# A change to a kernel

A Trainium2 kernel in raw Bass. Each change is traced through the code before it is run; then its result is given, and at the end why.

## The inputs

From the reference program:

~~~python
kernel_name = 'mk_macaron_d1_jaxref_r8_b2c473'
_drawn_inputs = setup_inputs
def setup_inputs(seed: int=0):
    np.random.seed(seed)
    _w = jnp.asarray
    def _L0_attn_setup():
        import jax, jax.numpy as jnp
        import numpy as np
        HIDDEN = 512
        HEAD_DIM = 128
        N_Q_HEADS = 32
        N_KV_HEADS = 8
        SLIDING_WINDOW = 128
        ROPE_THETA = 10000.0
        BATCH, SEQ = (1, 256)
        def _rope(t, pos):
            d = t.shape[-1]
            half = d // 2
            inv_freq = ROPE_THETA ** (-jnp.arange(half, dtype=jnp.float32) / half)
            ang = pos[:, None].astype(jnp.float32) * inv_freq[None, :]
            cos = jnp.cos(ang)[None, :, None, :]
            sin = jnp.sin(ang)[None, :, None, :]
            t1, t2 = (t[..., :half], t[..., half:])
            return jnp.concatenate([t1 * cos - t2 * sin, t1 * sin + t2 * cos], axis=-1)
        key = jax.random.key(seed)
        ks = jax.random.split(key, 5)
        w_scale = HIDDEN ** (-0.5)
        return {'x': jax.random.normal(ks[0], (BATCH, SEQ, HIDDEN), jnp.float32), 'wq': jax.random.normal(ks[1], (HIDDEN, N_Q_HEADS * HEAD_DIM), jnp.float32) * w_scale, 'wk': jax.random.normal(ks[2], (HIDDEN, N_KV_HEADS * HEAD_DIM), jnp.float32) * w_scale, 'wv': jax.random.normal(ks[3], (HIDDEN, N_KV_HEADS * HEAD_DIM), jnp.float32) * w_scale, 'wo': jax.random.normal(ks[4], (N_Q_HEADS * HEAD_DIM, HIDDEN), jnp.float32) * w_scale}
    _L0_attn_in = _L0_attn_setup()
    def _L0_ffn_setup():
        import jax, jax.numpy as jnp
        import numpy as np
        B, S, D, O, E, R = (2, 512, 512, 512, 8, 16)
        TOP_K = 2
        SCALING = 32.0 / 16.0
        key = jax.random.key(seed)
        k = jax.random.split(key, 6)
        x = jax.random.normal(k[0], (B, S, D), dtype=jnp.float32)
        W_base = jax.random.normal(k[1], (O, D), dtype=jnp.float32) * 0.02
        b_base = jax.random.normal(k[2], (O,), dtype=jnp.float32) * 0.02
        W_router = jax.random.normal(k[3], (E, D), dtype=jnp.float32) * 0.01
        lora_A = jax.random.normal(k[4], (E, R, D), dtype=jnp.float32) * (1.0 / np.sqrt(D))
        lora_B = jax.random.normal(k[5], (E, O, R), dtype=jnp.float32) * 0.02
        return {'x': x, 'W_base': W_base, 'b_base': b_base, 'W_router': W_router, 'lora_A': lora_A, 'lora_B': lora_B}
    _L0_ffn_in = _L0_ffn_setup()
    _d = {'L0_attn_x': _L0_attn_in['x'], 'L0_attn_wq': _L0_attn_in['wq'], 'L0_attn_wk': _L0_attn_in['wk'], 'L0_attn_wv': _L0_attn_in['wv'], 'L0_attn_wo': _L0_attn_in['wo'], 'L0_ffn_W_base': _L0_ffn_in['W_base'], 'L0_ffn_b_base': _L0_ffn_in['b_base'], 'L0_ffn_W_router': _L0_ffn_in['W_router'], 'L0_ffn_lora_A': _L0_ffn_in['lora_A'], 'L0_ffn_lora_B': _L0_ffn_in['lora_B']}
    _x0 = _d['L0_attn_x']
    _d['L0_attn_x'] = jax.random.normal(jax.random.fold_in(jax.random.key(seed), 1), (4, 256, 512), dtype=_x0.dtype)
    del _x0
    return _d
def setup_inputs(seed=0):
    import zlib
    import numpy as np
    out = dict(_drawn_inputs(seed))
    spreads = {}
    factors = {}
    for name, (base, spread) in spreads.items():
        noise = np.random.default_rng([zlib.crc32(name.encode()), seed]).standard_normal(out[name].shape)
        drawn = base * np.exp(spread * noise) if base else spread * noise
        out[name] = jnp.asarray(drawn.astype(out[name].dtype))
    for name, factor in factors.items():
        out[name] = (out[name] * factor).astype(out[name].dtype)
    return out
~~~

## The kernel

This version passes the check below. Parts that the changes do not touch are left out, as marked.

~~~python
from contextlib import ExitStack
import numpy as np
import concourse.bass as bass
import concourse.mybir as mybir
from concourse.alu_op_type import AluOpType as ALU
F32 = mybir.dt.float32
F32R = mybir.dt.float32r
I32 = mybir.dt.int32
ACT = mybir.ActivationFunctionType
P = 128
BATCH, SEQ, HID = 4, 256, 512
TOK = BATCH * SEQ
NT = TOK // P
KT = HID // P
HEADS, KV, DH = 32, 8, 128
G = HEADS // KV
WINDOW = 128
EXPERTS, RANK, OUT = 8, 16, 512
ER = EXPERTS * RANK
ARW = ER + EXPERTS
EPS = 1e-5
SCALE = DH ** -0.5
THETA = 10000.0
HALF = 512
HT = HALF // P
FAR = 3.0e38
FMAX = 3.4e38
RSQRT_MAGIC = 1597463007.0
NEWTON = 3
WARM = 7
RING = 5
SLOTS = 8
CHUNKS = (9,) * SLOTS
FIRST = [sum(CHUNKS[:s]) for s in range(SLOTS + 1)]
ENDS = {s: m for m in range(6) for s in range(SLOTS) if FIRST[s] < 12 * (m + 1) <= FIRST[s + 1]}
PASSES = ((0, 0), (0, 1), (1, 0))
assert WINDOW == P and SEQ == 2 * P and OUT == HID and G * DH == HID
def constants():
    ident = np.eye(P, dtype=np.float32)
    i, j = np.arange(P)[:, None], np.arange(P)[None, :]
    causal, past = j <= i, j > i
    mask = np.where(np.concatenate([causal, past, causal], axis=1), 0.0, FAR).astype(np.float32)
    side = np.stack([~causal.T, causal.T], axis=1).astype(np.float32)
    half = DH // 2
    inv = np.power(np.float32(THETA), -np.arange(half, dtype=np.float32) / np.float32(half)).astype(np.float32)
    ang = (inv[:, None] * np.arange(SEQ, dtype=np.float32)[None, :]).astype(np.float32)
    cos, sin = np.cos(ang).astype(np.float32), np.sin(ang).astype(np.float32)
    cos = np.concatenate([cos, cos], axis=0)
    sin = np.concatenate([-sin, sin], axis=0)
    neg = np.float32(-SCALE)
    rope = np.stack([cos, sin, neg * cos, neg * sin], axis=1).astype(np.float32)
    return ident, mask, np.ascontiguousarray(side), np.ascontiguousarray(rope)
def macaron(nc, x_in, wq, wk, wv, wo, w_base, b_base, w_router, lora_a, lora_b, ident_in, mask_in, side_in, rope_in, out):
    ctx = ExitStack()
    with ctx:
        def sb(name, shape, dt=F32):
            return ctx.enter_context(nc.sbuf_tensor(name, shape, dt))
        def sem(name):
            return ctx.enter_context(nc.semaphore(name))
        x = sb("x", [P, NT, HID])
        xnT = [sb(f"xnT_{s}", [P, KT, TOK], F32R) for s in ("hi", "lo")]
        ident = sb("ident", [P, P])
        mask = sb("mask", [P, 3 * P])
        rope = sb("rope", [P, 4, SEQ])
# ... lines 65 to 109 left out
        wb_keep = [nc.dram_tensor(f"wb_keep_{s}", [P, KT, OUT], F32, kind="Internal").ap() for s in ("hi", "lo")]
        bank = [ctx.enter_context(nc.psum_tensor(f"bank{i}", [P, 512], F32)) for i in range(8)]
        A, S, T, O, C = bank[0:2], bank[2:4], bank[4], bank[5:7], bank[7]
        OUTB = [[[bank[4], bank[5]], [bank[6], bank[7]]], [[bank[0], bank[1]], [bank[6], bank[7]]]]
        def ht_bank(f, pr):
            if f == 0:
                return bank[2] if pr == NT // 2 - 1 else bank[0]
            return bank[4] if pr else bank[3]
        def xt_bank(ln, t):
            if ln == 1 and 4 <= t < 6:
                return S[t % 2]
            if ln == 1 and t >= 6 or ln == 2 and t >= 2:
                return bank[4 + t % 2]
            return A[t % 2]
        def xn_buf(ln, t):
            if ln == 1:
                return (prob, sm)[t % 2][:, :, P:3 * P]
            return swap[:, t % 2, :].rearrange("p (a n) -> p a n", a=2)
        ident_landed, tables_landed = sem("ident_landed"), sem("tables_landed")
        x_landed = [sem(f"x_landed{i}") for i in range(NT // 2)]
# ... lines 130 to 144 left out
        conv_hi, conv_lo = sem("w_hi_done"), sem("w_lo_done")
        a_done, a_free = sem("proj_done"), sem("proj_bank_read")
        vcopy_done, vdiff_done, vt_done = sem("vT_copied"), sem("vT_diff"), sem("v_transposed")
        swap_done, t2_done, sum_done = sem("swap_done"), sem("sin_done"), sem("rope_sum_done")
# ... lines 149 to 156 left out
        def wait(eng, s, n):
            if not isinstance(n, int) or n > 0:
                eng.wait_ge(s, n)
        def v_half(t, i):
            return t.rearrange("p (b i n) -> p b i n", b=2, i=2)[:, :, i, :]
        def wk_pos(g):
            return 10 * g
        def wq_pos(g, i):
            return 10 * g + 1 + i
        def wv_pos(g):
            return 10 * g + 5
        def wo_pos(g, i):
            return 10 * g + 6 + i
        def wk_lo(g):
            return 10 * g + 1
        def wq_lo(g, i):
            return 10 * g + 2 + i
        def wv_lo(g):
            return 10 * g + 6
        def wo_lo(g, i):
            return 10 * g + 7 + i
        def rstd_steps(engine, then, t0, t1):
            vr, y, a, b = var[:, t0:t1], rstd[:, t0:t1], nt1[:, t0:t1], nt2[:, t0:t1]
            then(engine.tensor_scalar(vr, mv[:, t0:t1, 1], EPS, None, ALU.add))
            then(engine.tensor_scalar(y.bitcast(I32), vr.bitcast(I32), -0.5, RSQRT_MAGIC, ALU.mult, ALU.add))
            for _ in range(NEWTON):
                then(engine.tensor_tensor(a, y, y, ALU.mult))
                if engine is nc.vector:
                    then(engine.scalar_tensor_tensor(b, a, -0.5, vr, ALU.mult, ALU.mult))
                    then(engine.scalar_tensor_tensor(y, b, 1.5, y, ALU.add, ALU.mult))
                else:
                    then(engine.tensor_tensor(b, a, vr, ALU.mult))
                    then(engine.tensor_scalar(b, b, -0.5, 1.5, ALU.mult, ALU.add))
# ... lines 190 to 192 left out
        def _(sp):
# ... lines 194 to 205 left out
            def piece(slot, src):
                sp.dma_start(raw[:, slot, :] if len(src.shape) == 2 else
                             raw[:, slot, :].rearrange("p (t n) -> p t n", t=KT), src).then_inc(raw_landed[slot], 16)
            def wk_src(w, g):
                return w[:, bass.ds(g * DH, DH)].rearrange("(t p) n -> p t n", p=P)
            def wq_src(g, i):
                return wq[i * P:(i + 1) * P, bass.ds(g * (G * DH), G * DH)]
            def group(g, last):
                order = [("o", i) for i in range(G)]
                if not last:
                    order += [("k", 0)] + [("q", i) for i in range(KT)] + [("v", 0)]
                for kind, i in order:
                    if kind == "k":
                        sp.wait_ge(conv_lo, wv_lo(g))
                        off, src = 4, wk_src(wk, g + 1)
                    elif kind == "o":
                        sp.wait_ge(conv_lo, wq_lo(g, i))
                        off, src = i, wo[bass.ds(g * (G * DH) + i * DH, DH), :]
                    elif kind == "q":
                        sp.wait_ge(conv_lo, wo_lo(g, i))
                        off, src = 5 + i, wq_src(g + 1, i)
                    else:
                        sp.wait_ge(conv_lo, wk_lo(g + 1))
                        off, src = 9, wk_src(wv, g + 1)
                    piece((6 + off) % RING, src)
# ... lines 231 to 243 left out
            sp.wait_ge(kept, 32)
            sp.wait_ge(s_done, SLOTS * (2 * KV - 1))
            for s in range(2):
                sp.dma_start(wb[s].bitcast(F32), wb_keep[s]).then_inc(refetched, 16)
# ... lines 248 to 253 left out
        def _(pool):
# ... lines 255 to 258 left out
            def bias(f, t):
                if f == 0 and t == 0:
                    pool.wait_ge(prep_hi, 8)
                pool.wait_ge(xn_done, NT * 2 * f + t + 1)
                nc.gpsimd.tensor_tensor(x[:, t, :], x[:, t, :], half_bias[:, :], ALU.add).then_inc(biased, 1)
            steps = [0]
            def then(ins):
                steps[0] += 1
                ins.then_inc(pool_step, 1)
                pool.wait_ge(pool_step, steps[0])
            def norm_rstd(ln, t0, t1):
                pool.wait_ge(aggr, NT * ln + t1)
                then(nc.gpsimd.tensor_scalar(shift[:, t0:t1], mv[:, t0:t1, 0], -1.0, None, ALU.mult))
                rstd_steps(nc.gpsimd, then, t0, t1)
                nc.gpsimd.tensor_tensor(shift[:, t0:t1], shift[:, t0:t1], rstd[:, t0:t1], ALU.mult).then_inc(rstd_done, 1)
            def split_lo(n, slot, hi, lo):
                pool.wait_ge(conv_hi, n + 1)
                src = raw[:, slot, :]
                if len(hi.shape) == 3:
                    src = src.rearrange("p (t n) -> p t n", t=KT)
                nc.gpsimd.tensor_tensor(lo, src, hi.bitcast(F32), ALU.subtract).then_inc(conv_lo, 1)
            def rope_sin(j, m):
                r = 5 * j + m
                w = swap[:, m % 2, :].rearrange("p (b s) -> p b s", b=2)
                tab = rope[:, 1 if m == 0 else 3, :].unsqueeze(1).broadcast_to([P, 2, SEQ])
                pool.wait_ge(swap_done, r + 1)
                nc.gpsimd.tensor_tensor(w, w, tab, ALU.mult).then_inc(t2_done, 1)
            def p_part(u, s):
                pool.wait_ge(ptlo_done, u + 1)
                pool.sem_inc(mask_turn, 1)
                h = s % G
                nc.gpsimd.affine_select(pT_both[:, :, 2, h, :], pT_both[:, :, 1, h, :].bitcast(F32),
                                        pattern=[[0, 2], [1, P]], compare_op=ALU.is_ge, fill=zero,
                                        base=0, channel_multiplier=-1).then_inc(parted, 1)
            def rope_lo(j, m, par):
                r = 5 * j + m
                hi = k[0][:, par, :] if m == 0 else q[0][:, par, m - 1, :]
                lo = k[1][:, par, :] if m == 0 else q[1][:, par, m - 1, :]
                pool.wait_ge(qhi_done, r + 1)
                nc.gpsimd.tensor_tensor(lo, rot[:, m % 2, :], hi.bitcast(F32), ALU.subtract).then_inc(qlo_done, 1)
            def weights(g, hf, s, last):
                if hf == 0 and s == 4:
                    for i in range(G):
                        split_lo(wo_pos(g, i), (6 + i) % RING, wo_s[0][:, i, :], wo_s[1][:, i, :])
                if hf == 0 and s == 5 and not last:
                    split_lo(wk_pos(g + 1), (6 + 4) % RING, wk_s[0][:, :, :], wk_s[1][:, :, :])
                if (hf, s) in ((0, 7), (1, 0)) and not last:
                    for i in ((0, 1) if hf == 0 else (2, 3)):
                        split_lo(wq_pos(g + 1, i), (6 + 5 + i) % RING, wq_s[0][:, i, :], wq_s[1][:, i, :])
                if hf == 1 and s == 2 and not last:
                    split_lo(wv_pos(g + 1), (6 + 9) % RING, wv_s[0][:, :, :], wv_s[1][:, :, :])
            def group(g, first, last):
                for hf in range(2):
                    for s in range(SLOTS):
                        split, m = (ENDS.get(c) if not (last and hf == 1) else None for c in (s - 1, s))
                        if m is not None and m < 5:
                            rope_sin(2 * g + hf + 1, m)
                        if last and hf == 1 and s in (1, 5):
                            norm_rstd(2, s // 2, s // 2 + 2)
                        if not (first and hf == 0 and s == 0):
                            p_part(16 * g + 8 * hf + s - 1, s - 1)
                        if split is not None and split < 5:
                            rope_lo(2 * g + hf + 1, split, 1 - hf)
                        weights(g, hf, s, last)
            norm_rstd(0, 2, 4)
            bias(0, 0)
            bias(0, 1)
            norm_rstd(0, 4, NT)
            bias(0, 2)
            bias(0, 3)
            split_lo(0, 0, wk_s[0][:, :, :], wk_s[1][:, :, :])
            norm_rstd(1, 0, 2)
            for i in range(KT - 1):
                split_lo(1 + i, (1 + i) % RING, wq_s[0][:, i, :], wq_s[1][:, i, :])
            norm_rstd(1, 2, 4)
            bias(0, 4)
            bias(0, 5)
            split_lo(KT, KT % RING, wq_s[0][:, KT - 1, :], wq_s[1][:, KT - 1, :])
            bias(0, 6)
            bias(0, 7)
            norm_rstd(1, 4, 6)
            split_lo(5, 0, wv_s[0][:, :, :], wv_s[1][:, :, :])
            for m in range(6):
                if m < 5:
                    rope_sin(0, m)
                if m:
                    rope_lo(0, m - 1, 0)
            group(0, True, False)
            with pool.Fori(1, KV - 1) as g:
                group(g, False, False)
            group(KV - 1, False, True)
            p_part(16 * KV - 1, SLOTS - 1)
            for t in range(NT):
                bias(1, t)
        @block.scalar
        def _(act):
# ... lines 355 to 358 left out
            def prepare_router():
                act.wait_ge(prep_tr, 1)
                nc.scalar.activation(ar[0][:, :, 0:ER], bank[2][:, :].rearrange("p (t n) -> p t n", t=KT),
                                     ACT.Copy).then_inc(prep_hi, 1)
                act.wait_ge(prep_tr, 2)
                nc.scalar.activation(ar[0][:, :, ER:ARW], bank[3][:, 0:KT * EXPERTS].rearrange("p (t n) -> p t n", t=KT),
                                     ACT.Copy).then_inc(prep_hi, 1)
            def prepare_dense(lo, hi):
                for d in range(lo, hi):
                    act.wait_ge(prep_tr, 3 + d)
                    nc.scalar.activation(wb[0][:, d, :], bank[4 + d][:, :], ACT.Copy).then_inc(prep_hi, 1)
            def prepare_lora_b():
                act.wait_ge(prep_tr, 7)
                nc.scalar.activation(lb[0][:, :], bank[6][:, :], ACT.Copy).then_inc(prep_hi, 1)
                act.wait_ge(prep_tr, 8)
                nc.scalar.activation(half_bias[:, :], bank[7][:, :], ACT.Copy, scale=0.5).then_inc(prep_hi, 1)
            def x_hi(ln, t):
                i = NT * ln + t
                act.wait_ge(tr_done, i + 1)
                nc.scalar.activation(xnT[0][:, :, t * P:(t + 1) * P],
                                     xt_bank(ln, t)[:, :].rearrange("p (c n) -> p c n", c=KT), ACT.Copy).then_inc(xhi_done, 1)
            def xn(ln, t):
                i = NT * ln + t
                wait(act, tr_done, i - 1)
                nc.scalar.activation(xn_buf(ln, t), x[:, t, :].rearrange("p (a n) -> p a n", a=2), ACT.Identity,
                                     bias=shift[:, t:t + 1], scale=rstd[:, t:t + 1]).then_inc(xn_done, 1)
            def ht_hi(f, pr):
                p = 4 * f + pr
                act.wait_ge(ht_done, p + 1)
                wait(act, out_done, NT * f + 2 * (pr - 1))
                nc.scalar.activation(oT[0][:, pr % 2, 0, 0:2, :], ht_bank(f, pr)[:, 0:2 * P].rearrange("p (i n) -> p i n", i=2),
                                     ACT.Copy).then_inc(hthi_done, 1)
            def router_copy(f, pr):
                p = 4 * f + pr
                act.wait_ge(ar_done, p + 1)
                for i in range(2):
                    last = nc.scalar.activation(ar_part[:, i, :], S[i][:, ARW:2 * ARW], ACT.Copy)
                last.then_inc(ar_copied, 1)
            def router_exp(f, pr):
                p = 4 * f + pr
                act.wait_ge(esub_done, p + 1)
                if p == 0:
                    act.wait_ge(preset, 3)
                nc.scalar.activation(ebuf[:, pr % 2, :, 0:EXPERTS], esub[:, :, :], ACT.Exp).then_inc(e_done, 1)
            def split_hi(n, slot, count, dst):
                act.wait_ge(raw_landed[slot], 16 * count)
                src = raw[:, slot, :]
                if len(dst.shape) == 3:
                    src = src.rearrange("p (t n) -> p t n", t=KT)
                nc.scalar.activation(dst, src, ACT.Copy).then_inc(conv_hi, 1)
            def weights(g, hf, s, last, part):
                def count(off):
                    return 2 * g + (6 + off) // RING + 1
                if hf == 0 and s == 4:
                    for i in part:
                        wait(act, c_done, 8 * g)
                        split_hi(wo_pos(g, i), (6 + i) % RING, count(i), wo_s[0][:, i, :])
                if hf == 0 and s == 5 and part[0] and not last:
                    act.wait_ge(a_done, 6 * (2 * g + 1) + 1)
                    split_hi(wk_pos(g + 1), (6 + 4) % RING, count(4), wk_s[0][:, :, :])
                if hf == 0 and s == 7 and not last:
                    for i in part:
                        act.wait_ge(a_done, 6 * (2 * g + 1) + 5)
                        split_hi(wq_pos(g + 1, i), (11 + i) % RING, count(5 + i), wq_s[0][:, i, :])
                if hf == 1 and s == 2 and part[0] and not last:
                    act.wait_ge(a_done, 6 * (2 * g + 1) + 6)
                    split_hi(wv_pos(g + 1), 15 % RING, count(9), wv_s[0][:, :, :])
            def rope_swap(j, m):
                r = 5 * j + m
                act.wait_ge(a_done, 6 * j + m + 1)
                wait(act, sum_done, {0: r, 1: r - 2}.get(m, r - 1))
                half = DH // 2
                for a, b in ((0, half), (half, 0)):
                    last = nc.scalar.activation(swap[a:a + half, m % 2, :], A[m % 2][b:b + half, :], ACT.Copy)
                    last.then_inc(swap_done, 1) if a else None
            def rope_hi(j, m, par):
                r = 5 * j + m
                hi = k[0][:, par, :] if m == 0 else q[0][:, par, m - 1, :]
                act.wait_ge(sum_done, r + 1)
                wait(act, s_done, SLOTS * (j - 1))
                nc.scalar.activation(hi, rot[:, m % 2, :], ACT.Copy).then_inc(qhi_done, 1)
            def v_copy(j):
                act.wait_ge(a_done, 6 * j + 6)
                act.wait_ge(sum_done, 5 * j + 4)
                nc.scalar.activation(v_half(swap[:, 1, :], 0), v_half(A[1][:, :], 0), ACT.Copy).then_inc(vcopy_done, 1)
            def v_hi(j, par):
                act.wait_ge(vt_done, j + 1)
                wait(act, pv_done, 4 * (j - 1))
                nc.scalar.activation(v[0][:, par, :, :], A[1][:, :].rearrange("p (t n) -> p t n", t=HT),
                                     ACT.Copy).then_inc(vhi_done, 1)
            def softmax_exp(u, s):
                act.wait_ge(min_done, u + 1)
                for i, (lo, hi) in enumerate(((0, P), (P, 2 * P))):
                    src = S[s % 2][:, 2 * P:3 * P] if i else sm[:, s % 2, 0:P]
                    last = nc.scalar.activation(S[s % 2][:, lo:hi], src, ACT.Exp,
                                                bias=nmax[:, s % 2, i:i + 1], scale=-1.0,
                                                accum_out=rsum[:, s % 2, i:i + 1])
                last.then_inc(exp_done, 1)
            def p_hi(u, s, beta):
                act.wait_ge(t_done, u + 1)
                wait(act, pv_done, 2 * beta)
                nc.scalar.activation(pT[0][:, 0:2, s % G, :], T[:, 0:2 * P].rearrange("p (c n) -> p c n", c=2),
                                     ACT.Copy).then_inc(pthi_done, 1)
            def o_hi(beta, par):
                for i in range(2):
                    act.wait_ge(pv_done, 2 * beta + i + 1)
                    wait(act, c_done, 2 * (beta - 1))
                    nc.scalar.activation(oT[0][:, par, i, :, :], O[i][:, :].rearrange("p (h n) -> p h n", h=G),
                                         ACT.Copy).then_inc(othi_done, 1)
            def group(g, first, last):
                for hf in range(2):
                    for s in range(SLOTS):
                        u, beta, b = 16 * g + 8 * hf + s, 4 * g + 2 * hf + s // G, s // G
                        start = first and hf == 0
                        softmax_exp(u, s)
                        if s == 0:
                            v_hi(2 * g + hf, hf)
                        weights(g, hf, s, last, (0, 1))
                        split, m = (ENDS.get(c) if not (last and hf == 1) else None for c in (s - 1, s))
                        if m == 5:
                            v_copy(2 * g + hf + 1)
                        elif m is not None:
                            rope_swap(2 * g + hf + 1, m)
                        if not (start and s == 0):
                            p_hi(u - 1, s - 1, beta - (s % G == 0))
                        if last and hf == 1 and s == 2:
                            act.wait_ge(sum_done, 5 * 2 * KV)
                            act.wait_ge(vt_done, 2 * KV)
                            act.wait_ge(rstd_done, 6)
                            xn(2, 0)
                            xn(2, 1)
                        if last and hf == 1 and s == 3:
                            x_hi(2, 0)
                            x_hi(2, 1)
                        if last and hf == 1 and s == 7:
                            act.wait_ge(rstd_done, 7)
                            xn(2, 2)
                            xn(2, 3)
                        if s % G == 1 and not (start and b == 0):
                            o_hi(beta - 1, (b + 1) % 2)
                        if split is not None and split < 5:
                            rope_hi(2 * g + hf + 1, split, 1 - hf)
                        weights(g, hf, s, last, (2, 3))
            act.wait_ge(warm_ready, 1)
            nc.scalar.activation(rsum[:, 0, 0:1], sm[:, 0, 0:1], ACT.Exp)
            prepare_router()
            prepare_dense(0, KT // 2)
            x_hi(0, 0)
            x_hi(0, 1)
            prepare_dense(KT // 2, KT)
            router_copy(0, 0)
            act.wait_ge(rstd_done, 1)
            act.wait_ge(xn_done, 2)
            xn(0, 2)
            router_exp(0, 0)
            xn(0, 3)
            x_hi(0, 2)
            x_hi(0, 3)
            prepare_lora_b()
            ht_hi(0, 0)
            router_copy(0, 1)
            router_exp(0, 1)
            act.wait_ge(rstd_done, 2)
            xn(0, 4)
            xn(0, 5)
            split_hi(0, 0, 1, wk_s[0][:, :, :])
            x_hi(0, 4)
            x_hi(0, 5)
            ht_hi(0, 1)
            router_copy(0, 2)
            xn(0, 6)
# ... lines 530 to 553 left out
            act.wait_ge(kept, 32)
            rope_swap(0, 0)
            x_hi(1, 4)
            x_hi(1, 5)
            act.wait_ge(shift_done, 1)
            xn(1, 6)
            xn(1, 7)
            rope_swap(0, 1)
            rope_hi(0, 0, 0)
            rope_swap(0, 2)
            rope_hi(0, 1, 0)
            x_hi(1, 6)
            x_hi(1, 7)
            rope_swap(0, 3)
            rope_hi(0, 2, 0)
            rope_swap(0, 4)
            rope_hi(0, 3, 0)
            v_copy(0)
            rope_hi(0, 4, 0)
            group(0, True, False)
            with act.Fori(1, KV - 1) as g:
                group(g, False, False)
            group(KV - 1, False, True)
            p_hi(16 * KV - 1, SLOTS - 1, 4 * KV - 1)
            o_hi(4 * KV - 1, 1)
            router_copy(1, 0)
# ... lines 580 to 595 left out
        def _(dve):
            steps = [0]
            def then(ins):
                steps[0] += 1
                ins.then_inc(step, 1)
                dve.wait_ge(step, steps[0])
            def norm_stats(ln, t):
                if ln == 0 and t % 2 == 0:
                    dve.wait_ge(x_landed[t // 2], 16)
                elif ln == 1:
                    dve.wait_ge(x_out, t + 1)
                elif ln == 2:
                    dve.wait_ge(x_added, 8 * (KV - 1) + t + 1)
                then(nc.vector.bn_stats(stats[:, t, :], x[:, t, :]))
                nc.vector.bn_aggr(mv[:, t, :], stats[:, t, :]).then_inc(aggr, 1)
            def norm_rstd(ln, t0, t1):
                dve.wait_ge(aggr, NT * ln + t1)
                rstd_steps(nc.vector, then, t0, t1)
                if ln:
                    nc.vector.scalar_tensor_tensor(shift[:, t0:t1], mv[:, t0:t1, 0], -1.0, rstd[:, t0:t1],
                                                   ALU.mult, ALU.mult).then_inc(shift_done, 1)
            def norm(ln, t0, t1):
                for t in range(t0, t1):
                    norm_stats(ln, t)
                norm_rstd(ln, t0, t1)
            def xn(ln, t):
                nc.vector.tensor_scalar(xn_buf(ln, t), x[:, t, :].rearrange("p (a n) -> p a n", a=2), mv[:, t, 0:1], rstd[:, t:t + 1],
                                        ALU.subtract, ALU.mult).then_inc(xn_done, 1)
            def x_lo(ln, t):
                i = NT * ln + t
                dve.wait_ge(xhi_done, i + 1)
                c = slice(t * P, (t + 1) * P)
                nc.vector.tensor_tensor(xnT[1][:, :, c], xt_bank(ln, t)[:, :].rearrange("p (c n) -> p c n", c=KT),
                                        xnT[0][:, :, c].bitcast(F32), ALU.subtract).then_inc(xlo_done, 1)
# ... lines 630 to 665 left out
            def ht_lo(f, pr):
                p = 4 * f + pr
                dve.wait_ge(hthi_done, p + 1)
                nc.vector.tensor_tensor(oT[1][:, pr % 2, 0, 0:2, :], ht_bank(f, pr)[:, 0:2 * P].rearrange("p (i n) -> p i n", i=2),
                                        oT[0][:, pr % 2, 0, 0:2, :].bitcast(F32), ALU.subtract).then_inc(htlo_done, 1)
            def ffn_out(f, pr):
                for i in range(2):
                    t = 2 * pr + i
                    dve.wait_ge(out_done, NT * f + t + 1)
                    dve.wait_ge(biased, NT * f + t + 1)
                    nc.vector.scalar_tensor_tensor(x[:, t, :], OUTB[f][pr % 2][i][:, :], 0.5, x[:, t, :],
                                                   ALU.mult, ALU.add).then_inc(x_out, 1)
# ... lines 678 to 684 left out
            def prepare_dense():
                for d in range(KT):
                    dve.wait_ge(prep_hi, 3 + d)
                    nc.vector.tensor_tensor(wb[1][:, d, :], bank[4 + d][:, :], wb[0][:, d, :].bitcast(F32),
                                            ALU.subtract).then_inc(prep_lo, 1)
            def prepare_lora_b():
                dve.wait_ge(prep_hi, 7)
                nc.vector.tensor_tensor(lb[1][:, :], bank[6][:, :], lb[0][:, :].bitcast(F32),
                                        ALU.subtract).then_inc(prep_lo, 1)
            def rope_cos(j, m):
                r = 5 * j + m
                dve.wait_ge(swap_done, r + 1)
                wait(dve, qlo_done, {0: r, 1: r - 2}.get(m, r - 1))
                nc.vector.tensor_tensor(rot[:, m % 2, :].rearrange("p (b s) -> p b s", b=2),
                                        A[m % 2][:, :].rearrange("p (b s) -> p b s", b=2),
                                        rope[:, 0 if m == 0 else 2, :].unsqueeze(1).broadcast_to([P, 2, SEQ]),
                                        ALU.mult).then_inc(a_free, 1)
            def rope_sum(j, m):
                r = 5 * j + m
                dve.wait_ge(t2_done, r + 1)
                dve.wait_ge(a_free, 6 * j + m + 1)
                nc.vector.tensor_tensor(rot[:, m % 2, :], rot[:, m % 2, :], swap[:, m % 2, :],
                                        ALU.add).then_inc(sum_done, 1)
            def v_diff(j):
                dve.wait_ge(vcopy_done, j + 1)
                nc.vector.tensor_tensor(v_half(swap[:, 1, :], 1), v_half(A[1][:, :], 1), v_half(swap[:, 1, :], 0),
                                        ALU.subtract).then_inc(vdiff_done, 1)
            def v_lo(j, par):
                dve.wait_ge(vhi_done, j + 1)
                nc.vector.tensor_tensor(v[1][:, par, :, :], A[1][:, :].rearrange("p (t n) -> p t n", t=HT),
                                        v[0][:, par, :, :].bitcast(F32), ALU.subtract).then_inc(a_free, 1)
            def softmax_min(u, s):
                dve.wait_ge(s_done, u + 1)
                wait(dve, exp_done, u - 1)
                sc = S[s % 2]
                nc.vector.tensor_tensor(sm[:, s % 2, 0:P], sc[:, P:2 * P], mask[:, 0:P], ALU.add).then_inc(part_done, 1)
                nc.vector.copy_predicated(sc[:, 2 * P:3 * P], mask[:, P:2 * P].bitcast(I32), sc[:, 3 * P:4 * P]).then_inc(part_done, 1)
                dve.wait_ge(part_done, 2 * u + 2)
                nc.vector.memset(gate[:, :], 0.0)
                nc.vector.tensor_tensor_reduce(sm[:, s % 2, 0:P], sc[:, 0:P], sm[:, s % 2, 0:P], 1.0, FMAX,
                                               ALU.add, ALU.min, nmax[:, s % 2, 0:1])
                nc.vector.tensor_reduce(nmax[:, s % 2, 1:2], sc[:, 2 * P:3 * P],
                                        axis=mybir.AxisListType.X, op=ALU.min).then_inc(min_done, 1)
            def softmax_norm(u, s):
                dve.wait_ge(exp_done, u + 1)
                nc.vector.reciprocal(rinv[:, s % 2, :], rsum[:, s % 2, :]).then_inc(rinv_done, 1)
                dve.wait_ge(rinv_done, u + 1)
                wait(dve, t_done, u - 1)
                nc.vector.tensor_tensor(prob[:, s % 2, 0:2 * P].rearrange("p (c n) -> p c n", c=2),
                                        S[s % 2][:, 0:2 * P].rearrange("p (c n) -> p c n", c=2),
                                        rinv[:, s % 2, :].unsqueeze(2).broadcast_to([P, 2, P]),
                                        ALU.mult).then_inc(norm_done, 1)
            def p_lo(u, s):
                dve.wait_ge(pthi_done, u + 1)
                nc.vector.tensor_tensor(pT[1][:, 0:2, s % G, :], T[:, 0:2 * P].rearrange("p (c n) -> p c n", c=2),
                                        pT[0][:, 0:2, s % G, :].bitcast(F32), ALU.subtract).then_inc(ptlo_done, 1)
            def o_lo(beta, par):
                for i in range(2):
                    dve.wait_ge(othi_done, 2 * beta + i + 1)
                    nc.vector.tensor_tensor(oT[1][:, par, i, :, :], O[i][:, :].rearrange("p (h n) -> p h n", h=G),
                                            oT[0][:, par, i, :, :].bitcast(F32), ALU.subtract).then_inc(otlo_done, 1)
            def x_add(beta, b, i):
                dve.wait_ge(c_done, 2 * beta + i + 1)
                wait(dve, x_added, 2 * beta + i)
                nc.vector.tensor_tensor(x[:, 2 * b + i, :], C[:, :], x[:, 2 * b + i, :], ALU.add).then_inc(x_added, 1)
            def ffn_start(s):
                if s in (0, 4):
                    norm_stats(2, s // 2)
                    norm_stats(2, s // 2 + 1)
                if s == 3:
                    x_lo(2, 0)
                    x_lo(2, 1)
            def group(g, first, last):
                for hf in range(2):
                    for s in range(SLOTS):
                        u, beta, b = 16 * g + 8 * hf + s, 4 * g + 2 * hf + s // G, 2 * hf + s // G
                        start = first and b == 0
                        split, m = (ENDS.get(c) if not (last and hf == 1) else None for c in (s - 1, s))
                        if s == 0 and not (last and hf == 1):
                            v_lo(2 * g + hf, hf)
                        if s % G == 3 and not start:
                            x_add(beta - 1, (b - 1) % BATCH, 0)
                        if s % G == 0 and not (first and b < 2):
                            x_add(beta - 2, (b - 2) % BATCH, 1)
                        softmax_norm(u, s)
                        if split is not None and split < 5:
                            rope_sum(2 * g + hf + 1, split)
                        if m is not None and m < 5:
                            rope_cos(2 * g + hf + 1, m)
                        if not (start and s == 0):
                            p_lo(u - 1, s - 1)
                        if m == 5:
                            v_diff(2 * g + hf + 1)
                        if s == 0 and last and hf == 1:
                            v_lo(2 * g + hf, hf)
                        if not (last and hf == 1 and s == SLOTS - 1):
                            softmax_min(u + 1, (s + 1) % SLOTS)
                        if s % G == 1 and not start:
                            o_lo(beta - 1, (b + 1) % 2)
                        if last and hf == 1:
                            ffn_start(s)
            nc.vector.memset(sm[:, 0, :], 0.0).then_inc(warm_ready, 1)
            norm(0, 0, 2)
            xn(0, 0)
            xn(0, 1)
            prepare_router()
            norm_stats(0, 2)
            norm_stats(0, 3)
            x_lo(0, 0)
            x_lo(0, 1)
            prepare_dense()
            router(0, 0)
            x_lo(0, 2)
            x_lo(0, 3)
            prepare_lora_b()
            norm_stats(0, 4)
            norm_stats(0, 5)
            ht_lo(0, 0)
            norm_stats(0, 6)
            norm_stats(0, 7)
            for pr in range(1, NT // 2):
                router(0, pr)
                ffn_out(0, pr - 1)
                norm_stats(1, 2 * pr - 2)
                ln, t = (0, 2 * pr + 2) if pr < NT // 2 - 1 else (1, 0)
                x_lo(ln, t)
                x_lo(ln, t + 1)
# ... lines 812 to 822 left out
            dve.wait_ge(tables_landed, 32)
            rope_cos(0, 0)
            rope_sum(0, 0)
            x_lo(1, 4)
            x_lo(1, 5)
            rope_cos(0, 1)
            rope_sum(0, 1)
            rope_cos(0, 2)
            rope_sum(0, 2)
            x_lo(1, 6)
            x_lo(1, 7)
            rope_cos(0, 3)
            rope_sum(0, 3)
            rope_cos(0, 4)
            v_diff(0)
            rope_sum(0, 4)
            softmax_min(0, 0)
            group(0, True, False)
# ... lines 841 to 843 left out
            x_add(4 * KV - 2, BATCH - 2, 1)
            p_lo(16 * KV - 1, SLOTS - 1)
            o_lo(4 * KV - 1, 1)
            router(1, 0)
# ... lines 848 to 868 left out
        def _(pe):
# ... lines 870 to 897 left out
            def x_transpose(ln, t):
                i = NT * ln + t
                pe.wait_ge(xn_done, i + 1)
                wait(pe, xlo_done, i - 1)
                for c in range(KT):
                    last = tp(xt_bank(ln, t)[:, c * P:(c + 1) * P], xn_buf(ln, t)[:, c // 2, c % 2 * P:(c % 2 + 1) * P], ident[:, :])
                last.then_inc(tr_done, 1)
# ... lines 905 to 934 left out
            def lora_out(f, pr):
                pe.wait_ge(htlo_done, 4 * f + pr + 1)
                for i in range(2):
                    for n, (a, b) in enumerate(PASSES):
                        last = mm(OUTB[f][pr % 2][i][:, :], oT[a][:, pr % 2, 0, i, :], lb[b][:, :],
                                  start=False, stop=(n == 2))
                    last.then_inc(out_done, 1)
            def project(j, hf, lo, hi, g):
                for n in range(lo, hi):
                    m, i = n // 12, n % 12
                    if i == 0:
                        wait(pe, a_free, 6 * j + m - 1)
                    if hf == 0 and i == 0 and m in (0, 1, 5):
                        pe.wait_ge(conv_hi, {0: wk_pos(g), 1: wq_pos(g, KT - 1), 5: wv_pos(g)}[m] + 1)
                    if hf == 0 and i == 2 * KT and m in (0, 1, 5):
                        pe.wait_ge(conv_lo, {0: wk_lo(g), 1: wq_lo(g, KT - 1), 5: wv_lo(g)}[m])
                    a, b = PASSES[i // KT]
                    d = i % KT
                    w = wk_s[a][:, d, :] if m == 0 else wv_s[a][:, d, :] if m == 5 else wq_s[a][:, d, (m - 1) * DH:m * DH]
                    last = mm(A[m % 2][:, :], w, xnT[b][:, d, hf * HALF:(hf + 1) * HALF],
                              start=(i == 0), stop=(i == 11))
                    if i == 11:
                        last.then_inc(a_done, 1)
            def v_transpose(j):
                pe.wait_ge(vdiff_done, j + 1)
                for t in range(HT):
                    last = tp(A[1][:, t * DH:(t + 1) * DH], swap[:, 1, t * P:(t + 1) * P], ident[:, :])
                last.then_inc(vt_done, 1)
# ... lines 963 to 973 left out
            def p_transpose(u, s):
                pe.wait_ge(norm_done, u + 1)
                wait(pe, ptlo_done, u)
                for c in range(2):
                    last = tp(T[:, c * P:(c + 1) * P], prob[:, s % 2, c * P:(c + 1) * P], ident[:, :])
                last.then_inc(t_done, 1)
            def values(beta, par, b, j):
                pe.wait_ge(a_free, 6 * j + 6)
                pe.wait_ge(ptlo_done, 4 * beta + 4)
                wait(pe, otlo_done, 2 * beta)
                for i, blocks in enumerate((((0, 0),), ((1, 0), (2, 1)))):
                    todo = [(blk, kb, a, c) for blk, kb in blocks for a, c in PASSES]
                    for n, (blk, kb, a, c) in enumerate(todo):
                        if n == len(PASSES):
                            pe.wait_ge(parted, 4 * beta + 4)
                        last = mm(O[i][:, :], v[a][:, par, 2 * b + kb, :], pT[c][:, blk, :, :],
                                  start=(n == 0), stop=(n == len(todo) - 1))
                    last.then_inc(pv_done, 1)
            def out_project(beta, par, i, g):
                pe.wait_ge(conv_hi, wo_pos(g, G - 1) + 1)
                pe.wait_ge(othi_done, 2 * beta + i + 1)
                wait(pe, x_added, 2 * beta + i)
                for n, (a, c) in enumerate(((0, 0), (0, 1), (1, 0))):
                    if c:
                        pe.wait_ge(conv_lo, wo_lo(g, G - 1))
                    if a:
                        pe.wait_ge(otlo_done, 2 * beta + i + 1)
                    for h in range(G):
                        last = mm(C[:, :], oT[a][:, par, i, h, :], wo_s[c][:, h, :],
                                  start=(h == 0 and n == 0), stop=(h == G - 1 and n == 2))
                last.then_inc(c_done, 1)
            def group(g, first, last):
                for hf in range(2):
                    j = 2 * g + hf
                    for s in range(SLOTS):
                        u, beta, b = 16 * g + 8 * hf + s, 4 * g + 2 * hf + s // G, 2 * hf + s // G
                        start = first and b == 0
                        if s == 0 and not start:
                            v_transpose(j)
                        if start and s == 0:
                            pe.wait_ge(xlo_done, 2 * NT)
                        if not (last and hf == 1):
                            project(j + 1, 1 - hf, FIRST[s], FIRST[s + 1], g + hf)
                        elif s >= 4:
                            if s == 4:
                                pe.wait_ge(refetched, 32)
                                pe.wait_ge(xlo_done, 2 * NT + 2)
                            dense(1, 0, 6 * (s - 4), 6 * (s - 3))
                        if s == 0 and start:
                            v_transpose(j)
                        prev_hf = ((b - 1) % BATCH) // 2
                        if s < SLOTS - 1:
                            scores(u + 1, s + 1, j, hf)
                        elif not (last and hf == 1):
                            scores(u + 1, 0, j + 1, 1 - hf)
                        if not (start and s == 0):
                            p_transpose(u - 1, s - 1)
                        if last and hf == 1 and s == 3:
                            x_transpose(2, 0)
                            x_transpose(2, 1)
                        if s % G == 1 and not start:
                            values(beta - 1, prev_hf, (b - 1) % 2, j - (s < G))
                        if s % G >= 2 and not start:
                            out_project(beta - 1, (b - 1) % 2, s % G - 2, g if b else g - 1)
            prepare()
            x_transpose(0, 0)
            x_transpose(0, 1)
            pe.wait_ge(prep_lo, 2)
            lora_router(0, 0)
            pe.wait_ge(prep_lo, 4)
            pe.wait_ge(prep_hi, 6)
            dense(0, 0, 0, KT)
            pe.wait_ge(prep_lo, 6)
            dense(0, 0, KT, 12)
            x_transpose(0, 2)
            x_transpose(0, 3)
            prepare_lora_b()
            dense(0, 0, 12, 24)
            h_transpose(0, 0)
            for pr in range(1, NT // 2):
                lora_router(0, pr)
                if pr == 1:
                    pe.wait_ge(prep_lo, 7)
                    pe.wait_ge(prep_hi, 8)
                lora_out(0, pr - 1)
                if pr < NT // 2 - 1:
                    dense(0, pr, 0, 20)
                    x_transpose(0, 2 * pr + 2)
                    x_transpose(0, 2 * pr + 3)
                    dense(0, pr, 20, 24)
                else:
                    dense(0, pr, 0, 12)
                    x_transpose(1, 0)
# ... lines 1067 to 1072 left out
            pe.wait_ge(xlo_done, NT + NT // 2)
            project(0, 0, 0, 12, 0)
            x_transpose(1, 4)
            x_transpose(1, 5)
            project(0, 0, 12, 36, 0)
            pe.wait_ge(x_out, 6)
            x_transpose(1, 6)
            x_transpose(1, 7)
            project(0, 0, 36, 72, 0)
            scores(0, 0, 0, 0)
            group(0, True, False)
            with pe.Fori(1, KV - 1) as g:
                group(g, False, False)
            group(KV - 1, False, True)
            p_transpose(16 * KV - 1, SLOTS - 1)
            lora_router(1, 0)
            values(4 * KV - 1, 1, 1, 2 * KV - 1)
# ... lines 1090 to 1096 left out
            for pr in range(1, NT // 2):
                lora_router(1, pr)
                if pr > 1:
                    lora_out(1, pr - 1)
                before = 16 if pr == 1 else 0
                if pr == 1:
                    pe.wait_ge(x_added, 8 * KV)
                dense(1, pr, 0, before)
                if pr < NT // 2 - 1:
                    x_transpose(2, 2 * pr + 2)
                    x_transpose(2, 2 * pr + 3)
                dense(1, pr, before, 16 if pr == NT // 2 - 1 else 24)
                h_transpose(1, pr)
                if pr == NT // 2 - 1:
                    dense(1, pr, 16, 24)
            lora_out(1, NT // 2 - 1)
_INS = ["L0_attn_x", "L0_attn_wq", "L0_attn_wk", "L0_attn_wv", "L0_attn_wo", "L0_ffn_W_base", "L0_ffn_b_base",
        "L0_ffn_W_router", "L0_ffn_lora_A", "L0_ffn_lora_B"]
def kernel(**inputs):
# ... lines 1116 to 1123 left out
    for name, a in arrays.items():
        args.append(nc.dram_tensor(name, a.shape, mybir.dt.from_np(a.dtype), kind="ExternalInput").ap())
    args.append(nc.dram_tensor("out", (BATCH, SEQ, HID), F32, kind="ExternalOutput").ap())
    macaron(nc, *args)
    r = run_bass_kernel_spmd(nc, [arrays], core_ids=[0])
    return r.results[0]["out"]
~~~

## The check

Each version is built for the chip and then run in the instruction-level simulator with its race detector on. The run must end, and the outputs must be finite and agree with the reference within bounds. A version can fail by a data race, a semaphore race, a deadlock, NaN or inf, wrong values, a read of memory that it has not written, or a refusal by the build. The simulator fills memory that was never written with NaN and refuses most reads of bytes that still belong to an earlier tile.

## Change 1, to the kernel above

~~~diff
--- before.py
+++ after.py
@@ -31,8 +31,21 @@
 RING = 5
 SLOTS = 8
 CHUNKS = (9,) * SLOTS
-FIRST = [sum(CHUNKS[:s]) for s in range(SLOTS + 1)]
-ENDS = {s: m for m in range(6) for s in range(SLOTS) if FIRST[s] < 12 * (m + 1) <= FIRST[s + 1]}
+FIRST_HALF = (9,) * SLOTS
+LAST_HALVES = ((8, 7, 8, 7, 8, 7, 8, 7), (6, 6, 0, 0, 0, 0, 0, 0))
+def spread(first, last, hf):
+    before = sum(LAST_HALVES[0]) if last and hf else 0
+    chunks = LAST_HALVES[hf] if last else FIRST_HALF if first and hf == 0 else CHUNKS
+    return [before + sum(chunks[:s]) for s in range(SLOTS + 1)]
+def ended(first, last, hf, s):
+    if s < 0:
+        return ended(first, last, 0, SLOTS - 1) if hf else None
+    pos = spread(first, last, hf)
+    return next((m for m in range(6) if pos[s] < 12 * (m + 1) <= pos[s + 1]), None)
+def v_slot(last, hf):
+    return 2 if last and hf else 0
+def target(g, last, hf):
+    return 2 * g + 1 if last else 2 * g + hf + 1
 PASSES = ((0, 0), (0, 1), (1, 0))
 assert WINDOW == P and SEQ == 2 * P and OUT == HID and G * DH == HID
 def constants():
@@ -310,15 +323,15 @@
             def group(g, first, last):
                 for hf in range(2):
                     for s in range(SLOTS):
-                        split, m = (ENDS.get(c) if not (last and hf == 1) else None for c in (s - 1, s))
+                        split, m = (ended(first, last, hf, c) for c in (s - 1, s))
                         if m is not None and m < 5:
-                            rope_sin(2 * g + hf + 1, m)
+                            rope_sin(target(g, last, hf), m)
                         if last and hf == 1 and s in (1, 5):
                             norm_rstd(2, s // 2, s // 2 + 2)
                         if not (first and hf == 0 and s == 0):
                             p_part(16 * g + 8 * hf + s - 1, s - 1)
                         if split is not None and split < 5:
-                            rope_lo(2 * g + hf + 1, split, 1 - hf)
+                            rope_lo(target(g, last, hf), split, 1 if last else 1 - hf)
                         weights(g, hf, s, last)
             norm_rstd(0, 2, 4)
             bias(0, 0)
@@ -471,14 +484,14 @@
                         u, beta, b = 16 * g + 8 * hf + s, 4 * g + 2 * hf + s // G, s // G
                         start = first and hf == 0
                         softmax_exp(u, s)
-                        if s == 0:
+                        if s == v_slot(last, hf):
                             v_hi(2 * g + hf, hf)
                         weights(g, hf, s, last, (0, 1))
-                        split, m = (ENDS.get(c) if not (last and hf == 1) else None for c in (s - 1, s))
+                        split, m = (ended(first, last, hf, c) for c in (s - 1, s))
                         if m == 5:
-                            v_copy(2 * g + hf + 1)
+                            v_copy(target(g, last, hf))
                         elif m is not None:
-                            rope_swap(2 * g + hf + 1, m)
+                            rope_swap(target(g, last, hf), m)
                         if not (start and s == 0):
                             p_hi(u - 1, s - 1, beta - (s % G == 0))
                         if last and hf == 1 and s == 2:
@@ -497,7 +510,7 @@
                         if s % G == 1 and not (start and b == 0):
                             o_hi(beta - 1, (b + 1) % 2)
                         if split is not None and split < 5:
-                            rope_hi(2 * g + hf + 1, split, 1 - hf)
+                            rope_hi(target(g, last, hf), split, 1 if last else 1 - hf)
                         weights(g, hf, s, last, (2, 3))
             act.wait_ge(warm_ready, 1)
             nc.scalar.activation(rsum[:, 0, 0:1], sm[:, 0, 0:1], ACT.Exp)
@@ -759,8 +772,8 @@
                     for s in range(SLOTS):
                         u, beta, b = 16 * g + 8 * hf + s, 4 * g + 2 * hf + s // G, 2 * hf + s // G
                         start = first and b == 0
-                        split, m = (ENDS.get(c) if not (last and hf == 1) else None for c in (s - 1, s))
-                        if s == 0 and not (last and hf == 1):
+                        split, m = (ended(first, last, hf, c) for c in (s - 1, s))
+                        if s == v_slot(last, hf) and not (last and hf == 1):
                             v_lo(2 * g + hf, hf)
                         if s % G == 3 and not start:
                             x_add(beta - 1, (b - 1) % BATCH, 0)
@@ -768,14 +781,14 @@
                             x_add(beta - 2, (b - 2) % BATCH, 1)
                         softmax_norm(u, s)
                         if split is not None and split < 5:
-                            rope_sum(2 * g + hf + 1, split)
+                            rope_sum(target(g, last, hf), split)
                         if m is not None and m < 5:
-                            rope_cos(2 * g + hf + 1, m)
+                            rope_cos(target(g, last, hf), m)
                         if not (start and s == 0):
                             p_lo(u - 1, s - 1)
                         if m == 5:
-                            v_diff(2 * g + hf + 1)
-                        if s == 0 and last and hf == 1:
+                            v_diff(target(g, last, hf))
+                        if s == v_slot(last, hf) and last and hf == 1:
                             v_lo(2 * g + hf, hf)
                         if not (last and hf == 1 and s == SLOTS - 1):
                             softmax_min(u + 1, (s + 1) % SLOTS)
@@ -1008,13 +1021,13 @@
                     for s in range(SLOTS):
                         u, beta, b = 16 * g + 8 * hf + s, 4 * g + 2 * hf + s // G, 2 * hf + s // G
                         start = first and b == 0
-                        if s == 0 and not start:
+                        if s == v_slot(last, hf) and not start:
                             v_transpose(j)
                         if start and s == 0:
                             pe.wait_ge(xlo_done, 2 * NT)
-                        if not (last and hf == 1):
-                            project(j + 1, 1 - hf, FIRST[s], FIRST[s + 1], g + hf)
-                        elif s >= 4:
+                        pos = spread(first, last, hf)
+                        project(target(g, last, hf), 1 if last else 1 - hf, pos[s], pos[s + 1], g if last else g + hf)
+                        if last and hf == 1 and s >= 4:
                             if s == 4:
                                 pe.wait_ge(refetched, 32)
                                 pe.wait_ge(xlo_done, 2 * NT + 2)
~~~

### Trace

1. Hunks in order.
- Constants: `FIRST`/`ENDS` become `spread` and `ended`; `LAST_HALVES`, `v_slot` and `target` are new.
- Pool group: `rope_sin` and `rope_lo` take the new indices (swap, rot, q/k; t2_done, qlo_done).
- Activation group, three places: `v_hi` moves to `v_slot`; `v_copy`, `rope_swap` and `rope_hi` take the new indices (A, swap, v, q/k).
- Vector group: `v_lo`, `rope_sum`, `rope_cos` and `v_diff` likewise (a_free, sum_done, vdiff_done).
- PE group: `v_transpose` moves, and `project` runs in both halves of the last group. The `dense` branch is now a separate `if`.

2. Do ordinary groups change? `CHUNKS` and `FIRST_HALF` are both nines, so positions are 0,9,...,72. For hf=1, s=0, `ended(...,-1)` gives slot 7 of half 0, where m=5 ends. The old `ENDS.get(-1)` gave None. Every use of `split` tests `split < 5`, so 5 does nothing. The first and middle trips are unchanged.

3. Last group, g=7, hf=0. Positions are 0,8,15,23,30,38,45,53,60. m=0 ends in slot 1 (12 in (8,15]), m=1 in slot 3, m=2 in 4, m=3 in 6 and m=4 in 7. For hf=1 positions are 60,66,72,72,...; m=5 ends in slot 1. At hf=1, s=0, `split` is 4, from the recursive case. Each m is handled exactly once, and 60+12=72 matmuls are issued.

4. Target and parity. `target(7, True, hf)` is 15 in both halves, parity 1, activations half 1, as j+1=15 and 1-hf=1 were. In `project`, hf=1 skips the conv_hi/conv_lo waits, as it did for j=15 before. The first matmul of m=5 waits a_free >= 6*15+4 = 94, which is `rope_cos(15,3)` on A[1], issued in Vector slot 6 of half 0. That closes the reuse of A[1] by the projection.

5. The rope chain across the boundary. `rope_cos(15,4)` is in Vector slot 7 of half 0; `rope_sum(15,4)` is in slot 0 of half 1, after `softmax_norm(120,0)`. Pool `rope_sin(15,4)` is issued at half 0, slot 7. `rope_hi` and `rope_lo` for m=4 are at half 1, slot 0. Could PE block? `scores(120,0,15,1)` is issued at half 0, slot 7. If it waits for all five products, qlo_done >= 80, then qlo needs `rope_sum(15,4)`, behind a norm that needs those very scores: a cycle. If it waits only for k and the first head (77), there is none. The waits of `scores` are left out, so this stays open.

6. The v path. `v_copy(15)` in Activation slot 1 waits `act.wait_ge(a_done, 6 * j + 6)` = 96, met by PE project slot 1, and sum_done >= 79, met by m=3. swap[:,1] was last read by `rope_sum(15,3)`, which is that count. `v_diff(15)` in Vector slot 1 waits vcopy_done 16. PE `v_transpose(15)` in slot 2 waits vdiff_done 16, so A[1] is read before it is rewritten. `v_hi(15,1)` in Activation slot 2 waits vt_done 16 and pv_done 56; its store into v parity 1 is clear of j=13's values. No cycle: the PE transpose opens slot 2, ahead of that slot's scores.

7. Does `values` still find v? In half 1, s=1, it uses j=14: a_free >= 90, from `v_lo(14)` in half 0, slot 0. At s=5 it uses j=15: a_free >= 96, which is `v_lo(15)`. Values read after they are written.

8. xn(2,0) and xn(2,1) overwrite swap in Activation slot 2. swap[:,0]: `rope_sum(15,4)` is covered by sum_done >= 80. swap[:,1]: the reader is `v_transpose(15)`, covered by vt_done >= 16. Clean.

9. The next writer of A[1]. `xt_bank(2, 1)` returns `A[t % 2]` = bank 1. PE issues `x_transpose(2,1)` at half 1, slot 3. A[1] holds the transposed v, read by `v_hi` and `v_lo`. The latter is in Vector slot 2 and reads `A[1][:, :].rearrange(...)`. Is that read ordered before the PE write?

10. Waits inside `x_transpose(2,1)`, i=17: `pe.wait_ge(xn_done, i + 1)` = 18, and xlo_done >= 16. xlo_done 16 was met by ln=1. xn_done 18 comes from Activation slot 2, whose xn calls follow `v_hi` and `p_hi` in Activation order and wait sum_done 80, vt_done 16, rstd_done 6. rstd_done 6 comes from Pool slot 1, needing the statistics of Vector slot 0. These cover `v_hi`, not `v_lo`.

11. Could earlier PE waits in slots 2 and 3 cover it? Vector order in half 1, slot 2 (u=122) is `softmax_norm(122)`, `p_lo(121)`, `v_lo(15)`, `softmax_min(123)`. PE slot 3 issues `p_transpose(122,2)`, waiting norm_done >= 123 and ptlo_done >= 122. Norm count 123 is `softmax_norm(122)`; ptlo count 122 is `p_lo(121)`. Both precede `v_lo` on the Vector queue, and an increment says nothing of a later instruction. `project` in slots 2 and 3 has lo == hi == 72, so its a_free wait is not executed.

12. Remaining PE instructions. `out_project` in slot 2 (beta-1=29, i=0) waits otlo_done >= 59, from Vector slot 1, and x_added >= 58, from slot 0. The slot 3 `out_project` comes after `x_transpose`. `values` is not called in slots 2 or 3. `scores(124,4)` in slot 3 refills S[0], last used by u=122, whose natural release is norm_done 123, again before `v_lo`; its lines are left out, so a stronger wait cannot be excluded. `softmax_min(123)`, the first Vector work behind `v_lo`, concerns S[1].

13. Why the old form closed: `v_lo(15)` sat in slot 0 after `p_lo`, and PE slot 3 waits a ptlo increment made in Vector slot 2, two slots later on the same queue. The move to slot 2 takes that margin away. No printed semaphore connects `v_lo` to `x_transpose(2,1)`.

14. What the pair means. PE writes all 512 columns of bank 1 on 128 partitions; Vector reads the same region. The Trainium skill's PSUM page says a TensorE write and a VectorE access on one bank and quadrant at once raise a collision and can return wrong data, so semaphores must guard the bank. Two Activation xn calls and four transposes into bank 0 normally delay PE, but that is time, not order.

15. Other places. `x_transpose(2,0)` writes bank 0; its last Vector reader is `rope_cos(15,4)`, before half 1: ordered. `dense(1,0,...)` keeps its slots 4 to 7 and waits. The refetch waits s_done 120, issued no later than before; what wb overlays is left out, and the m=5 projection now runs later beside it.

16. Weighing: the printed lines leave `v_lo(15)` and `x_transpose(2,1)` unordered on bank 1, on every schedule. Second comes the possible cycle of step 5, which depends on a wait in `scores` that is left out. The forecast is a data race, in the last group's second half.

Verdict before the run: it fails with a data race (chance of passing: 27 in 100).

### Result

The version failed with a data race.

~~~text
PsumBankConflict: PSUM bank conflict (core 0): PE WRITE(bank1) and the earlier DVE READ(bank1) both use PSUM bank 1, partitions 0-31, and nothing orders them: the earlier instruction is DVE instruction #1585 and engine PE is only synchronized with DVE instructions through #1584.
Prior Instruction I-3379 : DVE TensorTensor wait:S[v_hi]>=16 out=[dt.float32r@v_lo_set+512:[[1024, 128], [1, 512]]] in=[dt.float32@bank1_set:[[512, 128], [1, 512]], dt.float32@v_hi_set+512:[[1024, 128], [1, 512]]] op=AluOpType.subtract  update:S[proj_bank_read]++1
Current Instruction I-5695 :  PE Matmult wait:S[xT_lo]>=16 out=[dt.float32@bank1_set:[[512, 128], [1, 128]]] in=[dt.float32@ident_set:[[128, 128], [1, 128]], dt.float32@swap_set+512:[[1024, 128], [1, 128]]] start_tensor_calc=True stop_tensor_calc=True is_transpose=True tile_size=(128, 128) tile_position=(0, 0) 
~~~

## Trying a fix

Steps 9 to 13 found this fault. DVE #1585, updating `proj_bank_read`, is `v_lo(15)` reading bank1; the PE write is `x_transpose(2, 1)`, synchronized only through #1584. PE needs `a_free` at 96 before that transpose.

~~~diff
--- before.py
+++ after.py
@@ -1043,4 +1043,5 @@
                             p_transpose(u - 1, s - 1)
                         if last and hf == 1 and s == 3:
+                            pe.wait_ge(a_free, 6 * 2 * KV)
                             x_transpose(2, 0)
                             x_transpose(2, 1)
~~~

Each of the 16 values of j adds five `rope_cos` counts and one `v_lo` count, so 96 is reached only by `v_lo(15)`. That instruction needs `v_hi(15)` and PE work issued by slot 2, so the wait in slot 3 makes no cycle. It also orders the bank 0 reader. The remaining risk is a second conflict from the later m=5 work, in left-out lines such as the `wb` overlay; the printed waits make that unlikely. Chance of passing: 87 in 100.

The patched version passed the check.

The patched version passed, so the added wait orders the bank and makes no cycle; it was not run on a chip. It cures the fault and keeps the new spread. Standing before `x_transpose(2, 0)`, the wait also holds that bank 0 transpose behind `v_lo(15)` and gives up their possible overlap; between the two transposes would do. The forecast's doubt about `wb` was a guess at left-out lines, and no second fault showed.

## Why change 1 failed

The deciding rule is in both the message and the Trainium skill's PSUM page: different engines must be ordered on a bank and quadrant. Before the change, `v_lo(15)` stood two slots earlier on the Vector queue, so the ptlo wait in slot 3 covered it. That page says a simultaneous TensorE write and VectorE read raises an error and can corrupt the read, so a chip is exposed whenever the two overlap.

The trace in hindsight. Steps 9 to 11 and 13 decided it, and they hold.

Step 12 left the lines of `scores` open; the message shows that no wait there covered the read. Step 5's possible cycle also rested on `scores`. The patched version keeps the same schedule and ends, so that cycle is absent. Step 15's doubt about what wb overlays is settled for the simulator in the same way.

To carry over. When a PSUM bank's last read moves to a later slot, recount the waits that stand on the other engine's queue up to the bank's next write: a count from the instruction just before the read does not cover it.
